# A change to a kernel

A Trainium2 kernel in Tile. Each change is traced through the code before it is run; then its result is given, and at the end why.

## The inputs

From the reference program:

~~~python
kernel_name = 'mk_gnn_resnorm_d4_gnn_r16_2a0c18'
~~~

The reference program's inputs, by name, type and shape:

~~~text
x: float32 [6250, 128]
src: int32 [100000]
dst: int32 [100000]
edge_attr_16: float32 [100000, 16]
edge_type_8: int32 [100000]
edge_weight: float32 [100000]
L0_gnn_W: float32 [128, 128]
L0_gnn_edge_w: float32 [16, 128]
L0_gnn_b: float32 [128]
L1_gnn_weight: float32 [8, 128, 128]
L1_gnn_bias: float32 [128]
L2_gnn_mlp_w1: float32 [256, 64]
L2_gnn_mlp_b1: float32 [64]
L2_gnn_mlp_w2: float32 [64, 1]
L2_gnn_mlp_b2: float32 [1]
L2_gnn_conv_w: float32 [128, 128]
L2_gnn_conv_b: float32 [128]
L3_gnn_W1: float32 [4, 128, 128]
L3_gnn_b1: float32 [4, 128]
L3_gnn_W2: float32 [4, 128, 128]
L3_gnn_b2: float32 [4, 128]
~~~

## The kernel

This version passes the check below. Parts that the changes do not touch are left out, as marked.

~~~python
from contextlib import ExitStack
import concourse.bass as bass
import concourse.tile as tile
from concourse import mybir
from concourse.masks import make_identity
from concourse._compat import with_exitstack
F32 = mybir.dt.float32
F16 = mybir.dt.float16
F8 = mybir.dt.float8e4
I32 = mybir.dt.int32
AF = mybir.ActivationFunctionType
ALU = mybir.AluOpType
AX = mybir.AxisListType
PSUM = bass.MemoryType.PSUM
DRAM = bass.MemoryType.DRAM
P = 128
N = 6250
E = 100000
D = 128
NREL = 8
HID = 64
NLAY = 4
ADIM = 16
EPS = 1e-5
NC = (E + P - 1) // P
NCP = 784
NB = 13
NPAD = NB * 512
NROW = (N + P - 1) // P * P
STEP = 8
BACK = 60
WIN = 128
NBLK = (N + P - 1) // P
NBP = 56
SB = 256
NSB = (N + SB - 1) // SB
MARG = 8
G8 = 6
CPS = SB // STEP
SLOT_MAX = 15
# ... lines 41 to 46 stand in the diff
    return min(4, (N - 512 * b + P - 1) // P)
@with_exitstack
def gnn_kernel(ctx: ExitStack, tc: tile.TileContext, I, out):
    nc = tc.nc
    const = ctx.enter_context(tc.tile_pool(name="const", bufs=1))
    res = ctx.enter_context(tc.tile_pool(name="res", bufs=1))
    dr = ctx.enter_context(tc.tile_pool(name="dr", bufs=1, space=DRAM))
    wk = ps = None
    def pool_(name, bufs=1):
        return tc.tile_pool(name=name, bufs=bufs, reuse_waits="tile")
    def psum_(name):
        return tc.tile_pool(name=name, bufs=2, space=PSUM, reuse_waits="tile")
    def dtile(shape, dt, name):
        return dr.tile(shape, dt, name=name)
    src_i = const.tile([P, NCP], I32, name="src_i")
    nc.scalar.dma_start(src_i, I["src"])
    def load(name, shape, ap, eng=None):
        t = const.tile(shape, F32, name=name)
# ... lines 65 to 70 left out
    w0 = load("w0", [P, D], I["L0_gnn_W"])
    ident = const.tile([P, P], F32, name="ident")
    make_identity(nc, ident)
    iota = const.tile([P, P], F32, name="iota")
    nc.gpsimd.iota(iota, pattern=[[1, P]], base=0, channel_multiplier=0,
                   allow_small_or_imprecise_dtypes=True)
    pid = const.tile([P, 3], F32, name="pid")
    for k, base in enumerate((0, 1, P + 1)):
        nc.gpsimd.iota(pid[:, k:k + 1], pattern=[[0, 1]], base=base, channel_multiplier=1,
                       allow_small_or_imprecise_dtypes=True)
    zlhs = const.tile([P, P], F16, name="zlhs")
    nc.vector.memset(zlhs, 0.0)
    zrhs = const.tile([P, 512], F16, name="zrhs")
    nc.vector.memset(zrhs, 0.0)
    ones = const.tile([P, P], F32, name="ones")
    nc.vector.memset(ones, 1.0)
    T0 = dtile([NROW, D], F32, "T0")
    T1 = dtile([NROW * NREL, D], F32, "T1")
    XD = dtile([NPAD, D], F32, "XD")
    TXT = dtile([NPAD, D], F32, "TXT")
# ... lines 91 to 96 stand in the diff
        return t[512 * b:512 * b + P * n, :].rearrange("(k p) w -> p k w", p=P)
    def table0(b):
        n = nblocks(b)
        xt = wk.tile([P, 512], F32, name="xt", tag="xt", bufs=3)
        nc.sync.dma_start(xt, I["xT"][:, 512 * b:512 * (b + 1)])
        pm = ps.tile([P, 4, D], F32, name="pm", tag="n")
        for k in range(n):
            nc.tensor.matmul(pm[:, k, :], xt[:, P * k:P * (k + 1)], w0, start=True, stop=True)
        o = wk.tile([P, 4, D], F32, name="o0", tag="y")
        nc.scalar.copy(o[:, :n], pm[:, :n])
# ... lines 107 to 119 left out
    def rsqrt(r, v, t):
# ... lines 121 to 124 left out
        nc.vector.tensor_scalar(t, t, -0.5, 1.5, op0=ALU.mult, op1=ALU.add)
        nc.vector.tensor_mul(r, r, t)
    def layernorm(o, y, n):
        st = wk.tile([P, 4, 6], F32, name="st")
        mv = wk.tile([P, 4, 2], F32, name="mv")
        for k in range(n):
            nc.vector.bn_stats(st[:, k, :], y[:, k, :])
        for k in range(n):
            nc.vector.bn_aggr(mv[:, k, :], st[:, k, :])
        ve = wk.tile([P, 4], F32, name="ve")
        nc.vector.tensor_scalar(ve[:, :n], mv[:, :n, 1], EPS, None, op0=ALU.add)
        r = wk.tile([P, 4], F32, name="r")
        t = wk.tile([P, 4], F32, name="t")
        rsqrt(r[:, :n], ve[:, :n], t[:, :n])
        for k in range(n):
            nc.vector.tensor_scalar(o[:, k, :], y[:, k, :], mv[:, k, 0:1], r[:, k:k + 1],
                                    op0=ALU.subtract, op1=ALU.mult)
    def res_norm(o, b, pT, x, func, bias):
        n = nblocks(b)
        sT = wk.tile([P, 512], F32, name="sT", tag="sT")
        nc.scalar.activation(sT, pT, func, bias=bias, scale=1.0)
# ... lines 146 to 148 left out
        layernorm(o, y, n)
    def cols_of(x, n):
        pt = to_cols(x, n)
        xt = wk.tile([P, 4, D], F32, name="xc", tag="sT")
        nc.scalar.copy(xt[:, :n], pt[:, :n])
        return xt
    def residual(table):
        ahead = {}
        def get(b):
            for k in (b, b + 1):
                if k < NB and k not in ahead:
                    ahead[k] = wk.tile([P, 4, D], F32, name="xr")
                    n = nblocks(k)
                    nc.scalar.dma_start(ahead[k][:, :n], rows(table, k, D))
            return ahead[b]
        return get
    def table1(b, x):
        n = nblocks(b)
        xt = cols_of(x, n)
        for k in range(n):
            o = wk.tile([P, NREL, D], F32, name="o1")
            for h in range(2):
# ... lines 171 to 174 left out
                else:
                    nc.scalar.copy(o[:, 4 * h:4 * h + 4, :], pm)
            r0 = (512 * b + P * k) * NREL
            nc.sync.dma_start(T1[r0:r0 + P * NREL, :].rearrange("(p r) w -> p r w", r=NREL), o)
    def split(o, y, scale):
        nc.scalar.activation(o[0], y, AF.Copy, scale=scale)
        nc.vector.scalar_tensor_tensor(o[1], y, scale, o[0], op0=ALU.mult, op1=ALU.subtract)
    def node0(get):
        def f(b, pT):
# ... lines 184 to 186 left out
            nc.sync.dma_start(rows(XD, b, D), o[:, :n])
            table1(b, o)
        return f
    def node1(get):
        def f(b, pT):
            n = nblocks(b)
            o = wk.tile([P, 4, D], F32, name="xo")
            res_norm(o, b, pT, get(b), AF.Relu, b1)
            nc.sync.dma_start(rows(XD, b, D), o[:, :n])
# ... lines 196 to 198 left out
            for k in range(n):
# ... lines 200 to 202 left out
                nc.scalar.copy(ot[:, k, :], pm[:, 2 * HID:2 * HID + D])
            split([AB[:, 4 * b:4 * b + n, h, :] for h in range(2)], ab[:, :n], sab[:, 0:1])
            nc.sync.dma_start(rows(TXT, b, D), ot[:, :n])
        return f
    def gather(t, table, idx):
        nc.gpsimd.indirect_dma_start(out=t, out_offset=None, in_=table,
                                     in_offset=bass.IndirectOffsetOnAxis(ap=idx, axis=0))
    touch = {}
    for c in range(NC):
# ... lines 212 to 214 left out
    def windows():
        acc = {}
        def scatter(c, lhsT, oh):
            w = STEP * c - BACK
            for b in [b for b in touch if c in (touch[b][0], touch[b][-1]) or touch[b][0] < c < touch[b][-1]]:
                if c == touch[b][0]:
                    acc[b] = ps.tile([P, 512], F32, name="acc", tag="acc")
                    nc.tensor.matmul(acc[b], zlhs, zrhs, start=True, stop=False, skip_group_check=True)
                lo, hi = max(w, 512 * b), min(w + WIN, 512 * (b + 1))
# ... lines 224 to 227 left out
    def onehot(c, weight=None):
        oh = wk.tile([P, WIN], F32, name="oh", bufs=8)
# ... lines 230 to 236 left out
    def pass0(node, gp, bg):
        sc = windows()
        for g in range(NCP // 8):
# ... lines 240 to 242 left out
            for j in range(2):
# ... lines 244 to 247 left out
                G = gp.tile([P, 4, D], F32, name="G")
# ... lines 249 to 257 left out
    def pass1(node, gp, bg):
        sc = windows()
        for c0 in range(0, NC, 4):
            bg(c0)
            cs = range(c0, min(c0 + 4, NC))
            G = gp.tile([P, 4, D], F32, name="G")
# ... lines 264 to 268 left out
    def sort(pool):
        for J in range(NSB):
            c0 = CPS * J - MARG
            k0, k1 = max(0, -c0), min(8 * G8, NCP - c0)
# ... lines 273 to 318 left out
            for g in range(ng):
                os_ = pool.tile([P, P, 8], F16, name="os", bufs=3)
                nc.vector.tensor_tensor(os_, iow[:, :P, :], sl8[:, g, None, :].to_broadcast([P, P, 8]), op=ALU.is_equal)
# ... lines 322 to 325 left out
            nc.scalar.copy(sdl[:, J, :, :NBLK], put[:, :2 * NBLK].rearrange("p (h w) -> p h w", h=2))
            yield
            pt = ps.tile([NBLK, 2, P], F32, name="ptr", tag="bg")
            for h in range(2):
                nc.tensor.matmul(pt[:, h, :], sdl[:, J, h, :NBLK], ident16, start=True, stop=True)
            sr = pool.tile([NBLK, 2, P], F16, name="sr", bufs=2)
            nc.scalar.copy(sr, pt)
            nc.sync.dma_start(SD[J].rearrange("h i s -> i h s"), sr)
            yield
    def build(pool):
        for J in range(NSB):
            ct = pool.tile([P, NBLK, SB], F8, name="ct", bufs=2)
            od = OD[P * J:P * (J + 1), :]
            tot = ps.tile([P, 512], F32, name="tot", tag="bga", bufs=1)
            nc.tensor.matmul(tot, zlhs, zrhs, start=True, stop=False, skip_group_check=True)
            for i0 in range(0, NBLK, 8):
                n = min(8, NBLK - i0)
                oh_s = pool.tile([P, P, 8], F16, name="oh_s", bufs=2)
                oh_d = pool.tile([P, SB * 8], F8, name="oh_d", bufs=3)[:, :SB * n].rearrange("p (w c) -> p w c", c=n)
                nc.vector.tensor_tensor(oh_s[:, :, :n], iow[:, :P, :n],
                                        sdl[:, J, 0, None, i0:i0 + n].to_broadcast([P, P, n]), op=ALU.is_equal)
                yield
                nc.vector.tensor_tensor(oh_d, iow[:, :, :n], sdl[:, J, 1, None, i0:i0 + n].to_broadcast([P, SB, n]),
                                        op=ALU.is_equal, saturate=False)
                nc.sync.dma_start(od[:, SB * i0:SB * (i0 + n)], oh_d.rearrange("p w c -> p (w c)"))
                yield
                for c0 in range(0, n, 2):
                    m = min(2, n - c0)
                    pc = ps.tile([P, 2, SB], F32, name="pc", tag="bg")
                    for h in range(m):
                        i = i0 + c0 + h
                        own = 0 <= i - 2 * J < 2
                        nc.tensor.matmul(pc[:, h, :], oh_s[:, :, c0 + h], oh_d[:, :, c0 + h], start=True, stop=not own)
                        if own:
                            nc.tensor.matmul(pc[:, h, P * (i - 2 * J):P * (i - 2 * J + 1)], ident16, ident16,
                                             start=False, stop=True)
                        nc.tensor.matmul(tot[:, i:i + 1], oh_s[:, :, c0 + h], ones16[:, :1], start=False, stop=False,
                                         skip_group_check=True)
                        nc.tensor.matmul(tot[:1, P:P + SB], ones16[:, :1], oh_d[:, :, c0 + h], start=False,
                                         stop=(i == NBLK - 1), skip_group_check=True)
                    nc.scalar.activation(ct[:, i0 + c0:i0 + c0 + m, :], pc[:, :m], AF.Copy, saturate=False)
                    yield
            nc.sync.dma_start(CD[P * J:P * (J + 1), :], ct.rearrange("p i w -> p (i w)"))
            nc.vector.tensor_tensor(seen[:, 0, :], seen[:, 0, :], tot[:, :NBLK], op=ALU.add)
            nc.vector.tensor_tensor(seen[:, 1, :], seen[:, 1, :], tot[:, :NBLK], op=ALU.max)
            md = pool.tile([1, 1], F32, name="md")
            nc.vector.tensor_reduce(md, tot[:1, P:P + SB], AX.X, ALU.max)
            nc.vector.tensor_tensor(stat[:, 0:1], stat[:, 0:1], md, op=ALU.max)
            yield
    def paced(gen, steps, total):
        done = 0
        def bg(c):
            nonlocal done
            while done < steps * c // total:
                done += 1
                next(gen, None)
        return bg
    def pow2(sc, u):
        nc.vector.tensor_scalar(u, u, 1.01, 2.0 ** -100, op0=ALU.mult, op1=ALU.max)
        e = wk.tile([1, 2], I32, name="se")
        nc.vector.tensor_scalar(e[:, 1:2], u.bitcast(I32), 0x7F800000, None, op0=ALU.bitwise_and)
        nc.vector.tensor_scalar(e[:, 0:1], e[:, 1:2], -1.0, float(0x7F000000), op0=ALU.mult, op1=ALU.add)
        s = wk.tile([1, 2], F32, name="sf")
        nc.vector.tensor_scalar(s[:, 0:1], e[:, 0:1].bitcast(F32), 2.0 ** 14, None, op0=ALU.mult)
        nc.vector.tensor_scalar(s[:, 1:2], e[:, 1:2].bitcast(F32), 2.0 ** -14, None, op0=ALU.mult)
        pb = ps.tile([P, 512], F32, name="psc", tag="n")
        nc.tensor.matmul(pb[:, :2], ones[:1, :], s, start=True, stop=True)
        nc.vector.tensor_copy(sc, pb[:, :2])
    def max_to_one(o, t):
        m = wk.tile([P, 1], F32, name="mx")
        nc.vector.tensor_reduce(m, t, AX.X, ALU.max)
        pt = ps.tile([P, P], F32, name="pmx", tag="n")
        nc.tensor.transpose(pt[:1, :], m, ident)
        nc.vector.tensor_reduce(o, pt[:1, :], AX.X, ALU.max)
    def scales2():
        aw = wk.tile([P, 2 * HID + D], F32, name="aw", tag="sT")
        nc.scalar.activation(aw, w2cat, AF.Abs)
        am = wk.tile([1, 2 * HID], F32, name="am")
        nc.scalar.activation(am, mb1[:1], AF.Abs)
# ... lines 405 to 407 left out
        nc.vector.scalar_tensor_tensor(u, pc[:1, :2 * HID], LNMAX, am, op0=ALU.mult, op1=ALU.add)
        v = wk.tile([1, 2], F32, name="v2")
        nc.vector.tensor_reduce(v[:, 0:1], u, AX.X, ALU.max)
        nc.vector.tensor_reduce(v[:, 1:2], pc[:1, 2 * HID:2 * HID + D], AX.X, ALU.max)
        nc.vector.tensor_scalar(v[:, 1:2], v[:, 1:2], LNMAX, None, op0=ALU.mult)
        pow2(sab, v[:, 0:1])
        pow2(sxt, v[:, 1:2])
    def bounds3():
        aw1 = wk.tile([P, NLAY, D], F32, name="aw1", tag="sT")
        aw2 = wk.tile([P, NLAY, D], F32, name="aw2", tag="y")
        ab1 = wk.tile([P, NLAY], F32, name="ab1")
        ab2 = wk.tile([1, NLAY, D], F32, name="ab2", tag="sT")
        nc.scalar.activation(aw1, w31, AF.Abs)
        nc.scalar.activation(aw2, w32, AF.Abs)
        nc.scalar.activation(ab1, b31, AF.Abs)
        nc.scalar.activation(ab2, b32r[:1], AF.Abs)
        pc = ps.tile([P, 512], F32, name="pbc", tag="n")
        for l in range(NLAY):
            nc.tensor.matmul(pc[:, l:l + 1], aw1[:, l, :], ones[:, :1], start=True, stop=True)
        cs = wk.tile([P, NLAY], F32, name="cs1")
        nc.vector.tensor_copy(cs, pc[:, :NLAY])
        pa = ps.tile([P, 4, D], F32, name="pba", tag="n")
        for l in range(NLAY):
            nc.tensor.matmul(pa[:1, l, :], cs[:, l:l + 1], aw2[:, l, :], start=True, stop=True)
        nc.vector.tensor_reduce(ca, pa[:1], AX.X, ALU.max)
        pb = ps.tile([P, 4, D], F32, name="pbb", tag="n")
        for l in range(NLAY):
            nc.tensor.matmul(pb[:1, l, :], ab1[:, l:l + 1], aw2[:, l, :], start=True, stop=True)
# ... lines 436 to 442 stand in the diff
        else:
            max_to_one(u, big)
        nc.vector.scalar_tensor_tensor(u, stat[:, 0:1], 1.0, u, op0=ALU.add, op1=ALU.mult)
        nc.vector.tensor_mul(u, u, ca[:, l:l + 1])
        nc.vector.tensor_add(u, u, cbx[:, l:l + 1])
        pow2(sc, u)
    def halves(pool, J, h, name, pids):
        bc = pool.tile([P, len(h), NBLK * P], F16, name="bc", bufs=2)
        a = SD[J]
        nc.sync.dma_start(bc, bass.AP(tensor=a.tensor, offset=a.offset, ap=[[0, P], [1, len(h) * NBLK * P]]))
        for i0, i1 in ((0, 24), (24, NBLK)):
            ts = []
            for k, (hk, q) in enumerate(pids):
                t = pool.tile([P, 25, P], F16, name=f"{name}{k}", bufs=2)
                nc.vector.tensor_scalar(t[:, :i1 - i0].rearrange("p i s -> p (i s)"), bc[:, hk, P * i0:P * i1],
                                        pid[:, q:q + 1], None, op0=ALU.is_equal)
                ts.append(t)
            yield i0, i1, ts
    def edge_weights(pool):
        dg = [ps.tile([16, 13, 2, 16], F32, name=f"dg{k}", tag=f"dg{k}", bufs=1) for k in range(2)]
        for J in range(NSB):
            for i0, i1, (st, o0, o1) in halves(pool, J, (0, 1), "oh", ((0, 1), (1, 1), (1, 2))):
                for g0 in range(i0, i1, 8):
                    n = min(8, i1 - g0)
                    ph = ps.tile([P, 8, HID], F32, name="ph", tag="h", bufs=4)
                    for k in range(n):
                        i = g0 + k
                        parts = [(st, i, 0), (o0, 2 * J, HID)] + ([(o1, 2 * J + 1, HID)] if 2 * J + 1 < NBLK else [])
                        for q, (t, blk, f) in enumerate(parts):
                            for h in range(2):
                                nc.tensor.matmul(ph[:, k, :], t[:, i - i0, :], AB[:, blk, h, f:f + HID],
                                                 start=(q == 0 and h == 0), stop=(q == len(parts) - 1 and h == 1))
                    g = wk.tile([P, 8, HID], F32, name="ge")
# ... lines 476 to 482 stand in the diff
        for k, (j0, j1) in enumerate(((0, 13), (13, NSB))):
            nc.vector.tensor_reduce(dw[:, j0:j1, :], dg[k][:, :j1 - j0].rearrange("p j h l -> p j l h"), AX.X, ALU.add)
        nc.sync.dma_start(DEG[0].rearrange("(j h l) -> h j l", h=16, l=16), dw)
        dgr = pool.tile([NBLK, P], F32, name="dgr")
        nc.sync.dma_start(dgr, DEG[0, :NBLK * P].rearrange("(i p) -> i p", p=P))
        nc.vector.tensor_scalar(dgr, dgr, 1.0, None, op0=ALU.add)
        dr_, dt = pool.tile([NBLK, P], F32, name="dr_"), pool.tile([NBLK, P], F32, name="dt")
        rsqrt(dr_, dgr, dt)
        pt = ps.tile([P, 512], F32, name="pdt", tag="n")
        nc.tensor.transpose(pt[:, :NBLK], dr_, ident[:NBLK, :NBLK])
        for h in range(2):
            nc.vector.tensor_scalar(dinv[:, h, :], pt[:, :NBLK], sxt[:, h:h + 1], None, op0=ALU.mult)
    def degrees(pool, dg, J0):
        nc.scalar.activation(ew[:, J0:J0 + ZB, :], zed[:, J0:J0 + ZB, :], AF.Sigmoid, bias=mb2, scale=1.0)
        e2 = pool.tile([P, 2, ZB, NBP], F16, name="e2")
        split([e2[:, h] for h in range(2)], ew[:, J0:J0 + ZB, :], 1.0)
        def each(t):
            return t.rearrange("p (g c) -> p g c", c=8)[:, :, None, :].to_broadcast([P, NBP // 8, 16, 8])
        tab = iow[:, None, :16, :].to_broadcast([P, NBP // 8, 16, 8])
        for J in range(J0, J0 + ZB):
            dh = pool.tile([P, NBP // 8, 16, 8], F16, name="dh", bufs=2)
            nc.vector.tensor_tensor(dh, tab, each(dpart[:, 0, J, :]), op=ALU.is_equal)
            dl = pool.tile([P, 3, NBP // 8, 16, 8], F16, name="dl", bufs=2)
            nc.vector.tensor_tensor(dl[:, 2], tab, each(dpart[:, 1, J, :]), op=ALU.is_equal)
# ... lines 507 to 511 left out
    def messages(pool):
        tx = pool.tile([P, NBLK, 2, D], F16, name="tx")
        get, getx = residual(TXT), residual(XD)
        late = []
        def prepare(i):
            xr = get(i // 4)
            split([tx[:, i, h, :] for h in range(2)], xr[:, i % 4, :], dinv[:, 0, i:i + 1])
        def later():
            while late:
                late.pop(0)()
        def scatter(acc, od, i0, n, gs, w, first):
            def f():
                for k in range(n):
                    i = i0 + k
                    g, c = i // 8, i % 8
                    m = min(8, NBLK - 8 * g)
                    oh = od[:, SB * 8 * g:SB * (8 * g + m)].rearrange("p (w c) -> p w c", c=m)[:, :w, c]
                    for h in range(2):
                        nc.tensor.matmul(acc[:, :w], gs[:, h, k, :], oh, start=(first and k == 0 and h == 0), stop=False)
            return f
        def finish(J, acc, w):
            def f():
                kb = w // P
                for k in range(kb):
                    for h in range(2):
                        nc.tensor.matmul(acc[:, P * k:P * (k + 1)], tx[:, 2 * J + k, h, :], ident16, start=False,
                                         stop=(k == kb - 1 and h == 1))
                sT = wk.tile([P, SB], F32, name="s2")
                nc.scalar.copy(sT[:, :w], acc[:, :w])
                pt = to_rows(sT, kb)
                y = wk.tile([P, 2, D], F32, name="y2")
                for k in range(kb):
                    nc.vector.scalar_tensor_tensor(y[:, k, :], pt[:, k, :], dinv[:, 1, 2 * J + k:2 * J + k + 1], cb,
                                                   op0=ALU.mult, op1=ALU.add)
                xr = getx(J // 2)
                k0 = 2 * (J % 2)
                nc.vector.tensor_add(y[:, :kb], y[:, :kb], xr[:, k0:k0 + kb])
                o = wk.tile([P, 4, D], F32, name="xo")
# ... lines 550 to 555 stand in the diff
        for J in range(NSB):
            w = min(SB, NROW - SB * J)
            od = pool.tile([P, ODW], F8, name="od", bufs=2)
            nc.sync.dma_start(od, OD[P * J:P * (J + 1), :])
            acc = ps.tile([P, 512], F32, name="acc2", tag="acc")
            for i0, i1, (st,) in halves(pool, J, (0,), "os", ((0, 1),)):
                for g0 in range(i0, i1, 4):
                    n = min(4, i1 - g0)
                    if J == 0:
                        for i in range(g0 + 4, min(g0 + 8, NBLK)):
                            prepare(i)
                    pg = ps.tile([P, 4, D], F32, name="pg", tag="g", bufs=4)
                    for k in range(n):
# ... lines 569 to 624 stand in the diff
        zero = big.tile([P, 512], F32, name="zero")
        nc.vector.memset(zero, 0.0)
        X = [big.tile([P, 4, D], F32, name=f"X{b}") for b in range(NB)]
        XT_ = [big.tile([P, 4, D], F32, name=f"Xt{b}") for b in range(NB)]
        HT = [big.tile([P, 512], F32, name=f"Ht{b}") for b in range(NB)]
        ewt = big.tile([P, NCP], F32, name="ewt")
        degc = big.tile([P, 4 * NB], F32, name="degc")
        dv = big.tile([P, 4 * NB], F32, name="dv")
        dt = big.tile([P, 4 * NB], F32, name="dvt")
        TA = dtile([NROW, HID], F32, "TA")
        TB = dtile([NROW, HID], F32, "TB")
        TX = dtile([NROW, D], F32, "TX")
        T3 = [dtile([NROW, D], F32, f"T3_{i}") for i in range(2)]
        ACC = dtile([NPAD + P, D], F32, "ACC")
        dst_i = big.tile([P, NCP], I32, name="dst_i")
        nc.sync.dma_start(dst_i, I["dst"])
        dstf = big.tile([P, NCP], F32, name="dstf")
        nc.vector.tensor_copy(dstf, dst_i)
        di2 = big.tile([P, NCP], I32, name="di2")
        nc.vector.tensor_scalar(di2, dstf, 0.0, None, op0=ALU.max)
        lower = big.tile([P, P], F32, name="lower")
        nc.vector.tensor_scalar(lower, iota, pid[:, 0:1], None, op0=ALU.is_lt)
        trash = big.tile([P, 1], F32, name="trash")
        nc.vector.tensor_scalar(trash, pid[:, 0:1], float(TRASH), None, op0=ALU.add)
# ... lines 649 to 656 left out
        def add(i, msg):
            dc = pick(wk.tile([P, 1], F32, name="g_dc"), dstf[:, bass.ds(i, 1)], F32)
            pd = ps.tile([P, P], F32, name="g_pd", tag="n")
            nc.tensor.transpose(pd, dc.to_broadcast([P, P]), ident)
            M = wk.tile([P, P], F32, name="g_M")
            nc.vector.tensor_scalar(M, pd, dc, None, op0=ALU.is_equal)
# ... lines 663 to 667 left out
            nc.vector.tensor_reduce(f[:, 0:1], q, AX.X, ALU.add)
            nc.vector.tensor_scalar(f[:, 1:2], f[:, 0:1], 0.0, None, op0=ALU.is_equal)
            nc.vector.scalar_tensor_tensor(f[:, 1:2], dc, 0.0, f[:, 1:2], op0=ALU.is_ge, op1=ALU.mult)
# ... lines 671 to 675 left out
            gather(A, ACC, di)
# ... lines 677 to 680 left out
        def gath(i, table, idx, w=D):
            ix = pick(wk.tile([P, 1], I32, name="g_ix"), idx[:, bass.ds(i, 1)], I32)
            G = wk.tile([P, w], F32, name=f"g_G{w}")
            gather(G, table, ix)
            return G
        def finish(node):
            for b in range(NB):
                ar = wk.tile([P, 4, D], F32, name="g_ar")
                nc.sync.dma_start(ar, ACC[512 * b:512 * (b + 1), :].rearrange("(k p) w -> p k w", p=P))
                pT = ps.tile([P, 512], F32, name="g_pT", tag="acc")
                for k in range(4):
                    nc.tensor.transpose(pT[:, P * k:P * (k + 1)], ar[:, k, :], ident)
                node(b, pT)
        def weighted(i, G, wt):
            m = wk.tile([P, D], F32, name="g_m")
            wc = pick(wk.tile([P, 1], F32, name="g_wc"), wt[:, bass.ds(i, 1)], F32)
            nc.vector.tensor_scalar(m, G, wc, None, op0=ALU.mult)
            return m
        def g_node0(b, pT):
            res_norm(X[b], b, pT, X[b], AF.Identity, b0)
            table1(b, X[b])
        def g_node1(b, pT):
            res_norm(X[b], b, pT, X[b], AF.Relu, b1)
            n = nblocks(b)
            xt = cols_of(X[b], n)
            ab = wk.tile([P, 4, D], F32, name="ab")
            for k in range(n):
# ... lines 708 to 710 left out
                nc.scalar.copy(XT_[b][:, k, :], pm[:, 2 * HID:2 * HID + D])
            nc.sync.dma_start(rows(TA, b, HID), ab[:, :n, :HID])
            nc.sync.dma_start(rows(TB, b, HID), ab[:, :n, HID:])
        def g_deg(b, a):
            n = nblocks(b)
            r = wk.tile([1, 512], F32, name="g_row")
            nc.scalar.copy(r, a[:1, :])
# ... lines 718 to 720 left out
            nc.vector.tensor_scalar(degc[:, 4 * b:4 * b + n], pd[:, :n], 1.0, None, op0=ALU.add)
        def g_node2(b, pT):
            n = nblocks(b)
            sT = wk.tile([P, 512], F32, name="sT", tag="sT")
            nc.scalar.copy(sT, pT)
# ... lines 726 to 729 left out
            for k in range(n):
                nc.vector.scalar_tensor_tensor(y[:, k, :], t[:, k, :], dv[:, 4 * b + k:4 * b + k + 1], cb,
                                               op0=ALU.mult, op1=ALU.add)
            nc.vector.tensor_add(y[:, :n], y[:, :n], X[b][:, :n])
            layernorm(X[b], y, n)
            nc.sync.dma_start(rows(T3[0], b, D), X[b][:, :n])
            pt2 = to_cols(X[b], n)
            nc.scalar.copy(HT[b][:, :P * n], pt2[:, :n].rearrange("p k w -> p (k w)"))
        def g_node3(l):
            def f(b, pT):
                n = nblocks(b)
                w = P * n
                hT = wk.tile([P, 512], F32, name="hT", tag="sT")
                nc.vector.tensor_add(hT[:, :w], pT[:, :w], HT[b][:, :w])
                p1 = ps.tile([P, 512], F32, name="p1", tag="n")
                nc.tensor.matmul(p1[:, :w], w31[:, l, :], hT[:, :w], start=True, stop=True)
                yT = wk.tile([P, 512], F32, name="yT")
                nc.scalar.activation(yT[:, :w], p1[:, :w], AF.Relu, bias=b31[:, l:l + 1], scale=1.0)
                p2 = ps.tile([P, 4, D], F32, name="p2", tag="n")
# ... lines 749 to 751 left out
                for k in range(n):
                    nc.vector.tensor_add(y[:, k, :], p2[:, k, :], b32r[:, l, :])
                if l < NLAY - 1:
                    nc.sync.dma_start(rows(T3[(l + 1) % 2], b, D), y[:, :n])
                    p3 = ps.tile([P, 512], F32, name="p3", tag="n")
                    nc.tensor.matmul(p3[:, :w], w32[:, l, :], yT[:, :w], start=True, stop=True)
                    nc.scalar.activation(HT[b][:, :w], p3[:, :w], AF.Identity, bias=b32[:, l:l + 1], scale=1.0)
                else:
                    nc.vector.tensor_add(y[:, :n], y[:, :n], X[b][:, :n])
                    o = wk.tile([P, 4, D], F32, name="of", tag="xo")
                    layernorm(o, y, n)
                    for k in range(n):
                        r0 = 512 * b + P * k
                        m = min(P, N - r0)
                        nc.sync.dma_start(out[r0:r0 + m, :], o[:m, k, :])
            return f
        for b in range(NB):
            nc.scalar.dma_start(X[b], I["x"][512 * b:512 * (b + 1), :].rearrange("(k p) w -> p k w", p=P))
        clear()
        with tc.For_i(0, NCP // 8, 1) as g:
            at = wk.tile([P, P], F32, name="g_at")
            nc.sync.dma_start(at, I["attr"][:, bass.ds(g * P, P)])
            for j in range(2):
                pe = ps.tile([P, 4, D], F32, name="g_pe", tag="e", bufs=1)
                edge_ew(at, pe, j)
                for k in range(4):
                    i = g * 8 + (4 * j + k)
                    G = gath(i, T0, src_i)
                    m = wk.tile([P, D], F32, name="g_m")
                    nc.vector.tensor_mul(m, G, pe[:, k, :])
                    add(i, m)
        finish(g_node0)
        clear()
        with tc.For_i(0, NCP, 1) as i:
            add(i, weighted(i, gath(i, T1, idx1), norm))
        finish(g_node1)
        clear()
        with tc.For_i(0, NCP, 1) as i:
            ga = gath(i, TA, src_i, HID)
            ix = pick(wk.tile([P, 1], I32, name="g_ix2"), di2[:, bass.ds(i, 1)], I32)
            gb = wk.tile([P, HID], F32, name="g_gb")
            gather(gb, TB, ix)
# ... lines 794 to 800 left out
            nc.vector.tensor_reduce(z, q, AX.X, ALU.add)
            w = wk.tile([P, 1], F32, name="g_w")
            nc.scalar.activation(w, z, AF.Sigmoid, bias=mb2, scale=1.0)
            nc.vector.tensor_copy(ewt[:, bass.ds(i, 1)], w)
            m = wk.tile([P, D], F32, name="g_m")
            nc.vector.tensor_scalar(m, ones, w, None, op0=ALU.mult)
            add(i, m)
        finish(g_deg)
        rsqrt(dv[:, :NBLK], degc[:, :NBLK], dt[:, :NBLK])
        for b in range(NB):
            n = nblocks(b)
            for k in range(n):
                nc.vector.tensor_scalar(XT_[b][:, k, :], XT_[b][:, k, :], dv[:, 4 * b + k:4 * b + k + 1], None,
                                        op0=ALU.mult)
            nc.sync.dma_start(rows(TX, b, D), XT_[b][:, :n])
        clear()
        with tc.For_i(0, NCP, 1) as i:
            add(i, weighted(i, gath(i, TX, src_i), ewt))
        finish(g_node2)
        for l in range(NLAY):
            clear()
            with tc.For_i(0, NCP, 1) as i:
                add(i, gath(i, T3[l % 2], src_i))
            finish(g_node3(l))
    phase0 = ExitStack()
    ps = phase0.enter_context(psum_("ps0"))
    gp = phase0.enter_context(pool_("gp", 4))
    wk = phase0.enter_context(pool_("w0", 2))
    for b in range(NB):
        table0(b)
    norm = const.tile([P, NCP], F32, name="norm")
    nc.scalar.dma_start(norm, I["nrm"])
    rel = const.tile([P, NCP], F32, name="rel")
    idx1 = const.tile([P, NCP], I32, name="idx1")
    rel16 = const.tile([P, NCP], F16, name="rel16")
    hi16 = const.tile([P, NCP], F16, name="hi16")
    lo16 = const.tile([P, NCP], F16, name="lo16")
    cnt = const.tile([P, 1], F32, name="cnt")
    with pool_("chk") as ck:
# ... lines 840 to 844 left out
        nc.gpsimd.iota(wbase, pattern=[[STEP, NCP]], base=-BACK, channel_multiplier=0,
                       allow_small_or_imprecise_dtypes=True)
        nc.vector.tensor_sub(rel, dst_i, wbase)
        nc.vector.scalar_tensor_tensor(idx1, src_i, float(NREL), typ_i, op0=ALU.mult, op1=ALU.add)
        nc.vector.tensor_copy(rel16, rel)
        part = ck.tile([P, NCP], I32, name="part")
        nc.vector.tensor_scalar(part, src_i, 7, None, op0=ALU.arith_shift_right)
        nc.vector.tensor_scalar(hi16, part, 1.0, None, op0=ALU.add)
        part2 = ck.tile([P, NCP], I32, name="part2")
        nc.vector.tensor_scalar(part2, src_i, P - 1, None, op0=ALU.bitwise_and)
        nc.vector.tensor_scalar(lo16, part2, 1.0, None, op0=ALU.add)
        inw = ck.tile([P, NCP], F32, name="inw")
        in2 = ck.tile([P, NCP], F32, name="in2")
        nc.vector.tensor_scalar(inw, rel, 0.0, None, op0=ALU.is_ge)
        nc.vector.scalar_tensor_tensor(in2, rel, float(WIN - 1), inw, op0=ALU.is_le, op1=ALU.mult)
        nc.vector.tensor_reduce(cnt, in2, AX.X, ALU.add)
    iow = const.tile([P, SB, 8], F16, name="iow")
    nc.gpsimd.iota(iow, pattern=[[1, SB], [0, 8]], base=1, channel_multiplier=0,
                   allow_small_or_imprecise_dtypes=True)
    ramp = const.tile([P, 8 * G8], F16, name="ramp")
    nc.gpsimd.iota(ramp, pattern=[[STEP, 8 * G8]], base=1 - BACK - STEP * MARG, channel_multiplier=0,
# ... lines 866 to 871 stand in the diff
    nc.vector.tensor_scalar(tri, iota, pid[:, 0:1], None, op0=ALU.is_ge)
    late = const.tile([P, 2 * 8 * G8], F16, name="late")
    nc.vector.memset(late[:, :8 * G8], 0.0)
    nc.vector.memset(late[:, 8 * G8:], 1.0)
    ewm = const.tile([P, 8, D], F32, name="ewm")
    nc.vector.memset(ewm, 0.0)
    for g in range(8):
        nc.sync.dma_start(ewm[ADIM * g:ADIM * (g + 1), g, :], I["L0_gnn_edge_w"])
    b0 = column("b0", I["L0_gnn_b"])
    w1r = load("w1r", [P, NREL, D], I["L1_gnn_weight"].rearrange("r i o -> i r o"))
    b1 = column("b1", I["L1_gnn_bias"])
    w2cat = const.tile([P, 2 * HID + D], F32, name="w2cat")
# ... lines 884 to 886 left out
    mb1 = const.tile([P, 2 * HID], F32, name="mb1")
# ... lines 888 to 890 left out
    mw2 = const.tile([P, 8, HID], F32, name="mw2")
# ... lines 892 to 895 left out
    w31 = load("w31", [P, NLAY, D], I["L3_gnn_W1"].rearrange("l i o -> i l o"))
    w32 = load("w32", [P, NLAY, D], I["L3_gnn_W2"].rearrange("l i o -> i l o"))
    b31 = const.tile([P, NLAY], F32, name="b31")
    b32 = const.tile([P, NLAY], F32, name="b32")
    b32r = const.tile([P, NLAY, D], F32, name="b32r")
    a1, a2 = I["L3_gnn_b1"], I["L3_gnn_b2"]
    with nc.allow_non_contiguous_dma(reason="biases as columns"):
        for l in range(NLAY):
            nc.sync.dma_start(b31[:, l:l + 1], bass.AP(tensor=a1.tensor, offset=a1.offset + l * D, ap=[[1, P], [1, 1]]))
            nc.sync.dma_start(b32[:, l:l + 1], bass.AP(tensor=a2.tensor, offset=a2.offset + l * D, ap=[[1, P], [1, 1]]))
    nc.sync.dma_start(b32r, bass.AP(tensor=a2.tensor, offset=a2.offset, ap=[[0, P], [D, NLAY], [1, D]]))
    sdl = res.tile([P, NSB, 2, NBP], F16, name="sdl")
    nc.vector.memset(sdl, 0.0)
    zed = res.tile([P, NSB, NBP], F32, name="zed")
    nc.vector.memset(zed, 0.0)
    ew = res.tile([P, NSB, NBP], F32, name="ew")
    dpart = res.tile([P, 2, NSB, NBP], F16, name="dpart")
    dinv = res.tile([P, 2, NBLK], F32, name="dinv")
    seen = res.tile([P, 2, NBLK], F32, name="seen")
    nc.vector.memset(seen, 0.0)
    stat = res.tile([1, 8], F32, name="stat")
# ... lines 917 to 924 stand in the diff
    with pool_("sort") as pool:
        gen = sort(pool)
        pass0(node0(residual(I["x"])), gp, paced(gen, 630, NC))
        for _ in gen:
            pass
    phase0.close()
    abp = ExitStack()
    AB = abp.enter_context(pool_("ab")).tile([P, NBLK, 2, D], F16, name="AB")
    with psum_("ps1") as ps, pool_("gp1", 4) as gp, pool_("w1", 2) as wk, pool_("build") as pool:
        scales2()
        gen = build(pool)
        pass1(node1(residual(XD)), gp, paced(gen, 950, NC))
        for _ in gen:
            pass
        bounds3()
        fin = wk.tile([P, 2], F32, name="fin", bufs=1)
        nc.vector.tensor_reduce(fin[:, 0:1], seen[:, 0, :], AX.X, ALU.add)
# ... lines 942 to 944 left out
        nc.vector.tensor_reduce(stat[:, 1:2], cps[:1, :2], AX.X, ALU.min)
# ... lines 946 to 949 left out
        di = pool.tile([P, NSB, NBP], I32, name="di")
        nc.vector.tensor_scalar(di, sdl[:, :, 1, :], -1.0, None, op0=ALU.add)
        dq = pool.tile([P, NSB, NBP], I32, name="dq")
        nc.vector.tensor_scalar(dq, di, 4, None, op0=ALU.arith_shift_right)
        nc.vector.tensor_scalar(dpart[:, 0], dq, 1.0, None, op0=ALU.add)
        nc.vector.tensor_scalar(dq, di, 15, None, op0=ALU.bitwise_and)
        nc.vector.tensor_scalar(dpart[:, 1], dq, 1.0, None, op0=ALU.add)
    with psum_("ps2") as ps, pool_("w2", 2) as wk, pool_("two") as pool:
        edge_weights(pool)
    abp.close()
    with pool_("xp0") as xpool:
        XP = xpool.tile([P, NBLK, 2, D], F16, name="xp0")
# ... lines 962 to 973 stand in the diff
                tc.tile_pool(name="gen", bufs=2) as pool:
            general(pool, bp)
_WEIGHTS = ["L0_gnn_W", "L0_gnn_edge_w", "L0_gnn_b", "L1_gnn_weight", "L1_gnn_bias", "L2_gnn_mlp_w1", "L2_gnn_mlp_b1",
            "L2_gnn_mlp_w2", "L2_gnn_mlp_b2", "L2_gnn_conv_w", "L2_gnn_conv_b", "L3_gnn_W1", "L3_gnn_b1", "L3_gnn_W2",
            "L3_gnn_b2"]
def kernel(**inputs):
    import numpy as np
    import concourse.bacc as bacc
    from concourse.bass_utils import run_bass_kernel_spmd as run
# ... lines 983 to 988 left out
    x[:N] = a["x"]
# ... lines 990 to 992 left out
    arrays = {
        "src": by_chunk(a["src"], 0), "dst": by_chunk(a["dst"], -1), "typ": by_chunk(a["edge_type_8"], 0),
# ... lines 995 to 1000 left out
    I = {k: nc.dram_tensor(f"in_{k}_dram", v.shape, mybir.dt.from_np(v.dtype), kind="ExternalInput").ap()
         for k, v in arrays.items()}
    out = nc.dram_tensor("out_0_dram", (N, D), F32, kind="ExternalOutput").ap()
# ... lines 1004 to 1007 left out
~~~

## The check

Each version is built for the chip and then run in the instruction-level simulator with its race detector on. The run must end, and the outputs must be finite and agree with the reference within bounds. A version can fail by a data race, a semaphore race, a deadlock, NaN or inf, wrong values, a read of memory that it has not written, or a refusal by the build. The simulator fills memory that was never written with NaN and refuses most reads of bytes that still belong to an earlier tile. Tile gives a tile its slot at its first write; tiles of one tag take their slots in the order in which the code first writes them, while other ready work may be reordered; a deadlock over slots is found when the kernel is built. The race detector takes semaphore waits and drains, with what follows from them, as order. Queue order serves between TensorE's matmuls and transposes, except in the row-tile case below; on another engine it does not order a compute instruction's write after an earlier compute instruction's read, whatever the distance. It also counts as data races, when nothing orders them, two engines on one PSUM bank and 32-partition quadrant, reads included; two matmuls from different row tiles of one tiling mode into one bank and quadrant; and two Pool instructions in which different Q7 cores both read or both write the same 16 partitions, the cores being counted from each operand's start partition. A wait on an engine's compute instruction covers its earlier compute instructions. Most reads of SBUF or PSUM bytes last written under another tensor's name are refused, padding included.

## Change 1, to the kernel above

~~~diff
--- before.py
+++ after.py
@@ -41,6 +41,10 @@
 ODW = NBLK * SB
 LNMAX = 1.01 * (D - 1) ** 0.5
 S0 = 2.0 ** 11
+PN0 = 4608
+DEFER = 5
+GLAG = 24
+ZACT = 4
 ZB = 5
 TRASH = NPAD
 def nblocks(b):
@@ -91,6 +95,7 @@
     CD = dtile([NSB * P, ODW], F8, "CD")
     OD = dtile([NSB * P, ODW], F8, "OD")
     SD = dtile([NSB, 2, NBLK, P], F16, "SD")
+    TP = [dtile([NROW, 2 * D], F16, f"TP{k}") for k in range(2)]
     DEG = dtile([1, NSB * SB], F32, "DEG")
     def rows(t, b, w):
         n = nblocks(b)
@@ -436,7 +441,7 @@
         t = wk.tile([1, NLAY, D], F32, name="tb", tag="y")
         nc.vector.tensor_add(t, pb[:1], ab2)
         nc.vector.tensor_reduce(cbx, t, AX.X, ALU.max)
-    def scale3(l, sc):
+    def scale3(l, sc, big):
         u = wk.tile([1, 1], F32, name="su")
         if l == 0:
             nc.vector.memset(u, LNMAX)
@@ -476,7 +481,11 @@
                     nc.scalar.activation(g[:, :n], ph[:, :n], AF.Gelu, scale=sab[:, 1:2])
                     q = wk.tile([P, 8, HID], F32, name="gq")
                     nc.gpsimd.tensor_mul(q[:, :n], g[:, :n], mw2[:, :n])
-                    nc.vector.tensor_reduce(zed[:, J, g0:g0 + n], q[:, :n], AX.X, ALU.add)
+                    na = min(n, ZACT)
+                    for k in range(na):
+                        nc.scalar.activation(g[:, k, :], q[:, k, :], AF.Copy, accum_out=zed[:, J, g0 + k:g0 + k + 1])
+                    if n > na:
+                        nc.vector.tensor_reduce(zed[:, J, g0 + na:g0 + n], q[:, na:n], AX.X, ALU.add)
             if J % ZB == ZB - 1:
                 degrees(pool, dg, J - ZB + 1)
         dw = pool.tile([16, NSB, 16], F32, name="dw")
@@ -550,6 +559,7 @@
                 layernorm(o, y, kb)
                 nc.sync.dma_start(XD[SB * J:SB * J + w, :].rearrange("(k p) w -> p k w", p=P), o[:, :kb])
                 split([XP[:, 2 * J:2 * J + kb, h, :] for h in range(2)], o[:, :kb], S0)
+                nc.sync.dma_start(rows3(0, J, kb), XP[:, 2 * J:2 * J + kb])
             return f
         for i in range(4):
             prepare(i)
@@ -569,56 +579,132 @@
                         for h in range(2):
                             nc.tensor.matmul(pg[:, k, :], st[:, g0 + k - i0, :], tx[:, g0 + k, h, :],
                                              start=(h == 0), stop=(h == 1))
+                    gw = wk.tile([P, 4, D], F32, name="gw", bufs=3)
+                    nc.vector.tensor_tensor(gw[:, :n], pg[:, :n], ew[:, J, g0:g0 + n, None].to_broadcast([P, n, D]),
+                                            op=ALU.mult)
                     gs = pool.tile([P, 2, 4, D], F16, name="gs", bufs=4)
-                    for k in range(n):
-                        i = g0 + k
-                        split([gs[:, h, k, :] for h in range(2)], pg[:, k, :], ew[:, J, i:i + 1])
+                    nc.scalar.copy(gs[:, 0, :n], gw[:, :n])
+                    nc.gpsimd.tensor_sub(gs[:, 1, :n], gw[:, :n], gs[:, 0, :n])
                     later()
                     late.append(scatter(acc, od, g0, n, gs, w, g0 == 0))
             late.append(finish(J, acc, w))
         later()
-    def dense_layer(l, xp, xn, sc, scn, pool):
-        if l < NLAY - 1:
-            scale3(l, scn)
-        getx = residual(XD)
-        for J in range(NSB):
-            w = min(SB, NROW - SB * J)
+    def rows3(l, J, kb):
+        return TP[l % 2][SB * J:SB * J + P * kb, :].rearrange("(k p) (h w) -> p k h w", p=P, h=2)
+    def last_stage(pool, XN):
+        xp = [XP, XN]
+        tasks = []
+        step = 0
+        bigs = [wk.tile([P, NSB], F32, name=f"big{k}", bufs=1) for k in range(2)]
+        scl = [wk.tile([P, 2], F32, name=f"scl{k}", bufs=1) for k in range(2)]
+        nc.vector.memset(scl[0][:, 0:1], S0)
+        nc.vector.memset(scl[0][:, 1:2], 1.0 / S0)
+        dense = [(J, min(SB, PN0 - SB * J)) for j, J in enumerate(range((PN0 + SB - 1) // SB))]
+        chunks = [c for c in range(NC) if STEP * c - BACK + WIN > PN0]
+        nsteps = len(dense) * NBLK
+        def tick():
+            nonlocal step
+            step += 1
+            while tasks and tasks[0][0] <= step:
+                tasks.pop(0)[1]()
+        def after(n, f):
+            tasks.append((step + n, f))
+        def node(l, n0, w, acc, getx):
             kb = w // P
-            ct = pool.tile([P, NBLK, SB], F8, name="cd")
-            src = CD[P * J:P * (J + 1), :].rearrange("p (i w) -> p i w", w=SB)
-            for q in range(4):
-                i0, i1 = NBLK * q // 4, NBLK * (q + 1) // 4
-                nc.sync.dma_start(ct[:, i0:i1, :], src[:, i0:i1, :])
-            ph = ps.tile([P, 512], F32, name="ph", tag="acc")
-            for i in range(NBLK):
-                for h in range(2):
-                    nc.tensor.matmul(ph[:, :w], xp[:, i, h, :], ct[:, i, :w], start=(i == 0 and h == 0),
-                                     stop=(i == NBLK - 1 and h == 1))
-            hT = wk.tile([P, SB], F32, name="hT")
-            nc.scalar.activation(hT[:, :w], ph[:, :w], AF.Copy, scale=sc[:, 1:2])
-            p1 = ps.tile([P, 512], F32, name="p1", tag="m")
-            nc.tensor.matmul(p1[:, :w], w31[:, l, :], hT[:, :w], start=True, stop=True)
-            yT = wk.tile([P, SB], F32, name="yT")
-            nc.scalar.activation(yT[:, :w], p1[:, :w], AF.Relu, bias=b31[:, l:l + 1], scale=1.0)
-            p2 = ps.tile([P, 4, D], F32, name="p2", tag="n")
-            for k in range(kb):
-                nc.tensor.matmul(p2[:, k, :], yT[:, P * k:P * (k + 1)], w32[:, l, :], start=True, stop=True)
-            y = wk.tile([P, 2, D], F32, name="y3")
-            nc.vector.tensor_add(y[:, :kb], p2[:, :kb], b32r[:, l:l + 1, :].to_broadcast([P, kb, D]))
-            if l < NLAY - 1:
-                split([xn[:, 2 * J:2 * J + kb, h, :] for h in range(2)], y[:, :kb], scn[:, 0:1])
-                ay = wk.tile([P, SB], F32, name="ay")
-                nc.scalar.activation(ay[:, :w], y[:, :kb].rearrange("p k w -> p (k w)"), AF.Abs)
-                nc.vector.tensor_reduce(big[:, J:J + 1], ay[:, :w], AX.X, ALU.max)
-            else:
-                xr, k0 = getx(J // 2), 2 * (J % 2)
-                nc.vector.tensor_add(y[:, :kb], y[:, :kb], xr[:, k0:k0 + kb])
-                o = wk.tile([P, 4, D], F32, name="of")
-                layernorm(o, y, kb)
+            blk = n0 // P
+            hT = wk.tile([P, SB], F32, name="hT", bufs=3)
+            nc.scalar.activation(hT[:, :w], acc[:, :w], AF.Copy, scale=scl[l % 2][:, 1:2])
+            def first():
+                p1 = ps.tile([P, 512], F32, name="p1", tag="m")
+                nc.tensor.matmul(p1[:, :w], w31[:, l, :], hT[:, :w], start=True, stop=True)
+                yT = wk.tile([P, SB], F32, name="yT")
+                nc.scalar.activation(yT[:, :w], p1[:, :w], AF.Relu, bias=b31[:, l:l + 1], scale=1.0)
+                after(DEFER, lambda: second(yT))
+            def second(yT):
+                p2 = ps.tile([P, 4, D], F32, name="p2", tag="n")
                 for k in range(kb):
-                    r0 = SB * J + P * k
-                    m = min(P, N - r0)
-                    nc.sync.dma_start(out[r0:r0 + m, :], o[:m, k, :])
+                    nc.tensor.matmul(p2[:, k, :], yT[:, P * k:P * (k + 1)], w32[:, l, :], start=True, stop=True)
+                y = wk.tile([P, 2, D], F32, name="y3")
+                nc.vector.tensor_add(y[:, :kb], p2[:, :kb], b32r[:, l:l + 1, :].to_broadcast([P, kb, D]))
+                if l < NLAY - 1:
+                    xn = xp[(l + 1) % 2][:, blk:blk + kb]
+                    split([xn[:, :, h, :] for h in range(2)], y[:, :kb], scl[(l + 1) % 2][:, 0:1])
+                    nc.sync.dma_start(TP[(l + 1) % 2][n0:n0 + w, :].rearrange("(k p) (h w) -> p k h w", p=P, h=2), xn)
+                    ay = wk.tile([P, SB], F32, name="ay")
+                    nc.scalar.activation(ay[:, :w], y[:, :kb].rearrange("p k w -> p (k w)"), AF.Abs)
+                    nc.vector.tensor_reduce(bigs[l % 2][:, n0 // SB:n0 // SB + 1], ay[:, :w], AX.X, ALU.max)
+                else:
+                    xr, k0 = getx(n0 // 512), blk % 4
+                    nc.vector.tensor_add(y[:, :kb], y[:, :kb], xr[:, k0:k0 + kb])
+                    o = wk.tile([P, 4, D], F32, name="of")
+                    layernorm(o, y, kb)
+                    for k in range(kb):
+                        r0 = n0 + P * k
+                        m = min(P, N - r0)
+                        nc.sync.dma_start(out[r0:r0 + m, :], o[:m, k, :])
+            after(DEFER, first)
+        for l in range(NLAY):
+            xl = xp[l % 2]
+            getx = residual(XD)
+            ahead, accs = [], {}
+            queue = list(chunks)
+            def fetch():
+                if queue:
+                    c = queue.pop(0)
+                    G = wk.tile([P, 2, D], F16, name="G3", bufs=10)
+                    gather(G.rearrange("p h w -> p (h w)"), TP[l % 2], src_i[:, c:c + 1])
+                    ahead.append((c, G))
+            def one_chunk():
+                c, G = ahead.pop(0)
+                oh = wk.tile([P, WIN], F16, name="oh3", bufs=4)
+                nc.vector.tensor_scalar(oh, iota16, rel[:, c:c + 1], None, op0=ALU.is_equal)
+                w0 = STEP * c - BACK
+                for n0 in range(max(w0, PN0) // SB * SB, min(w0 + WIN, NROW), SB):
+                    na, nb = max(n0, PN0), min(n0 + SB, NROW)
+                    if n0 not in accs:
+                        accs[n0] = ps.tile([P, 512], F32, name="acg", tag="acg")
+                        nc.tensor.matmul(accs[n0][:, :SB], zlhs, zrhs[:, :SB], start=True, stop=False,
+                                         skip_group_check=True)
+                    lo, hi = max(w0, na), min(w0 + WIN, nb)
+                    for h in range(2):
+                        nc.tensor.matmul(accs[n0][:, lo - na:hi - na], G[:, h, :], oh[:, lo - w0:hi - w0],
+                                         start=False, stop=False, skip_group_check=True)
+                for n0 in sorted(accs):
+                    na, nb = max(n0, PN0), min(n0 + SB, NROW)
+                    if not ahead and not queue or w0 + STEP >= nb:
+                        for k in range((nb - na) // P):
+                            for h in range(2):
+                                nc.tensor.matmul(accs[n0][:, P * k:P * (k + 1)], xl[:, na // P + k, h, :], ident16,
+                                                 start=False, stop=(k == (nb - na) // P - 1 and h == 1),
+                                                 skip_group_check=True)
+                        node(l, na, nb - na, accs.pop(n0), getx)
+                fetch()
+            done = 0
+            for j, (J, w) in enumerate(dense):
+                ct = pool.tile([P, NBLK, SB], F8, name="cd")
+                src = CD[P * J:P * (J + 1), :].rearrange("p (i w) -> p i w", w=SB)
+                for q in range(4):
+                    i0, i1 = NBLK * q // 4, NBLK * (q + 1) // 4
+                    nc.sync.dma_start(ct[:, i0:i1, :], src[:, i0:i1, :])
+                ph = ps.tile([P, 512], F32, name="ph", tag="acc")
+                for i in range(NBLK):
+                    for h in range(2):
+                        nc.tensor.matmul(ph[:, :w], xl[:, i, h, :], ct[:, i, :w], start=(i == 0 and h == 0),
+                                         stop=(i == NBLK - 1 and h == 1))
+                    tick()
+                    if j == 0 and i == 2 * DEFER + 1:
+                        for _ in range(8):
+                            fetch()
+                    if j == 0 and i == 2 * DEFER + 8 and l < NLAY - 1:
+                        scale3(l, scl[(l + 1) % 2], bigs[(l + 1) % 2])
+                    m = j * NBLK + i + 1
+                    while done < len(chunks) * (m - GLAG) // (nsteps - GLAG):
+                        one_chunk()
+                        done += 1
+                node(l, SB * J, w, ph, getx)
+        while tasks:
+            step += 1
+            tick()
     def general(pool, big):
         nonlocal wk
         wk = pool
@@ -866,6 +952,8 @@
                    allow_small_or_imprecise_dtypes=True)
     ident16 = const.tile([P, P], F16, name="ident16")
     nc.vector.tensor_copy(ident16, ident)
+    iota16 = const.tile([P, P], F16, name="iota16")
+    nc.vector.tensor_copy(iota16, iota)
     ones16 = const.tile([P, P], F16, name="ones16")
     nc.vector.memset(ones16, 1.0)
     tri = const.tile([P, P], F16, name="tri")
@@ -917,8 +1005,6 @@
     nc.vector.memset(stat, 0.0)
     ca = res.tile([1, NLAY], F32, name="ca")
     cbx = res.tile([1, NLAY], F32, name="cbx")
-    big = res.tile([P, NSB], F32, name="big")
-    scl = [res.tile([P, 2], F32, name=f"scl{i}") for i in range(2)]
     sab = res.tile([P, 2], F32, name="sab")
     sxt = res.tile([P, 2], F32, name="sxt")
     bad = res.tile([1, 1], I32, name="bad")
@@ -962,12 +1048,7 @@
         with psum_("ps3") as ps, pool_("w3", 2) as wk, pool_("three") as pool:
             messages(pool)
         with psum_("ps4") as ps, pool_("w4", 2) as wk, pool_("xp1") as xpool2, pool_("cd", 3) as pool:
-            nc.vector.memset(scl[0][:, 0:1], S0)
-            nc.vector.memset(scl[0][:, 1:2], 1.0 / S0)
-            XN = xpool2.tile([P, NBLK, 2, D], F16, name="xp1")
-            for l in range(NLAY):
-                dense_layer(l, XP, XN, scl[l % 2], scl[(l + 1) % 2], pool)
-                XP, XN = XN, XP
+            last_stage(pool, xpool2.tile([P, NBLK, 2, D], F16, name="xp1"))
     flag = nc.values_load(bad, min_val=0, max_val=1)
     with tc.If(flag > 0):
         with tc.tile_pool(name="psg", bufs=2, space=PSUM) as ps, tc.tile_pool(name="big", bufs=1) as bp, \
~~~

### Trace

1. The hunks in order.
- Constants: PN0 = 4608, DEFER = 5, GLAG = 24, ZACT = 4.
- `TP`: two new DRAM tiles [6272, 256] F16.
- `scale3` takes `big` as an argument.
- `edge_weights`: up to four columns of `zed` per group come from ScalarE Copy with `accum_out`, main output into `g`.
- `finish` stores `XP` rows into `TP[0]` through `rows3`.
- `messages`: new `gw` [P,4,D] F32, bufs=3; `gs` halves from ScalarE and GpSimd.
- `dense_layer` becomes `last_stage`: dense blocks below node 4608, gathered chunks above. New tags `G3` (10), `oh3` (4), `big0/1`, `scl0/1`, PSUM tag `acg`; deferred `first` and `second`.
- `iota16` is added; `big` and `scl` leave `res`.

2. `zed`. Groups start at 0, 8, 16 (n = 8) and 24, 32, 40 (n = 8), 48 (n = 1). With n = 8 ScalarE fills columns g0..g0+3 and VectorE g0+4..g0+7. With n = 1, na = 1 and the reduce is skipped. All 49 columns are written. `g[:, k, :]` is overwritten after `gpsimd.tensor_mul` read it; the Copy reads `q`, which that multiply writes, so it waits on it. The `accum_out` operand is a [P,1] F32 SBUF slice. Whether the builder resets the accumulator per instruction is not in the printed lines.

3. `gw` and `gs`. The multiply takes one PSUM input, `pg`, and one SBUF broadcast, which respects the one-PSUM-input rule in the Trainium skill, PSUM — Partial Sum Buffer. `pg` now has one reader engine. `tensor_sub` has only SBUF operands, all starting at partition 0, so each Q7 core keeps its own 16 partitions. Its input `gs[:, 0]` is written by the `scalar.copy` one line above. The values match the old split: high half, then remainder.

4. `TP[0]`. NSB = 25, NROW = 6272. For J = 0..23, kb = 2; for J = 24, w = 128, kb = 1, rows 6144..6271. All rows are stored, F16 to F16, so no cast is asked of the sync queue. The shapes [P, kb, 2, D] agree on both sides. `rows3` is defined after `messages` but before the call.

5. PSUM in `ps4`. Tags `acc`, `m`, `n`, `acg`, two slots of 2 KiB each: 8 banks of 8. `pow2` and `max_to_one` use tag `n`. The printed lines add no fifth tag.

6. SBUF in the last stage. `XP` and `xp1` are 25,088 bytes each and `cd` is 3 × 12,544, as before. New: `G3` 5,120, `oh3` 1,024, one more `hT` 1,024, `iota16` 256. In `w3`, `gw` adds 6,144. The total cannot be formed, since some allocations are left out.

7. Chunk list. 8c + 68 > 4608 gives c = 568..781, 214 chunks; dense has J = 0..17; nsteps = 882.
- c = 568: w0 = 4484, n0 = 4608 only, lo = 4608, hi = 4612, `oh[:, 124:128]`.
- Block 4608 closes when w0 + 8 >= 4864, at c = 615 (w0 = 4860). Chunk 616 has w0 = 4868, past the block, so nothing is lost.
- Block 4864 opens when w0 + 128 > 4864, at c = 600. Block 5120 opens at c = 632, after 4608 was handed to `node`. At most two `acg` tiles live, matching bufs=2.
- Block 6144 has nb = 6272, w = 128; w0 + 8 >= 6272 needs c >= 791, so it closes on `not ahead and not queue` at c = 781. Block 5888 closes at c = 775.
At m = 882, done reaches 214. The zeroing matmul carries `start=True` over columns 0..255; later matmuls accumulate within those columns of its own bank.

8. One-hot values. `iota16` holds 0..127, exact in F16; `rel` is dst minus window base in F32, one pointer scalar. Equality selects the destination column. The self term uses `xl` against `ident16`, in the same scale as `TP`, since `TP` is a copy of `xn`.

9. `G3` slots. Eight tiles are fetched at step 12 of a layer; each `one_chunk` pops one and fetches one, so at most eight are outstanding against ten slots. The first chunk runs when 214·(m−24) >= 858, at m = 29, after the fetch.

10. Task order within a layer. `tasks` is popped from the front and every entry is step + 5, so it stays sorted. `second` is queued when `first` runs, and runs ten steps after `node`. Chunks come about every four steps, blocks close every 32 chunks, dense nodes every 49 steps. The two-slot tags `p1`, `yT`, `p2` are consumed within five steps; can three `yT` be live? At the layer end block 5888 closes near m = 858, then block 6144 and dense J = 17 both at m = 882. That is two `hT`, then two `yT`, which fit.

11. The layer boundary. Does layer l+1 read `xl` before layer l has written it in code order? Layer 0 ends at step S = 882 with two `first` tasks due at S+5: nodes 6144..6271 (block 48) and 4352..4607 (blocks 34, 35). In layer 1, the tick after i = 4 reaches S+5 and runs both; the `second` tasks run at S+10, the tick after i = 9. The matmuls for i = 0..9 read `xl[:, 0..9]`, written long before. Blocks 34, 35 and 48 are read at i = 34, 35, 48, after i = 9. Block 5888 finished near step 868. The suspicion closes.

12. `TP` and `bigs` at that boundary. The fetch stands at i = 11 and `scale3` at i = 18, both after i = 9. So the gathers from `TP[1]` follow its last stores. `scale3(1, scl[0], bigs[0])` reads the tile layer 0 wrote: columns 0..17 from dense nodes, 18..24 from 4608 // 256 onward, all 25. For l = 0 the `memset(u, LNMAX)` branch runs and the unwritten `bigs[1]` is not read.

13. `scl` reuse. In layer 0, `scale3` writes `scl[1]` at i = 18, before the first `second` at step 59. In layer 1 it overwrites `scl[0]`, whose last layer-0 readers are the `hT` activations at S. The deferred layer-0 `second` reads `scl[1]`, next overwritten in layer 2. `node` receives `l` and `getx` as arguments, so late closures keep their layer. `TP[0]` is overwritten by layer 1 only after all layer-0 gathers are traced.

14. Last layer residual. `getx` is now called out of order, with `xr` in two slots. Block 4608 closes at chunk 48, m = 24 + 48·858/214 ≈ 217, and asks for b = 9, prefetching 10. Dense J = 0 ran `second` at step 59: `get(0)` loaded tiles 0 and 1. J = 1 at 108 reuses 0. J = 2 at 157: `get(1)` loads tile 2 into the slot of tile 0, whose readers are done. J = 3 at 206 is the last reader of tile 1. At about step 227, `get(9)` loads tile 9, taking tile 1's slot, then tile 10. Tile 10 needs a slot held by tile 2 or tile 9. Tile 2 is read by J = 4 at 255 and J = 5 at 304.

15. Is that a cycle? Tile 10 could wait until J = 5 frees tile 2. But J = 4 calls `get(2)`, which prefetches tile 3, written after tile 10 in tag order. After J = 5, tile 10 takes the freed slot; tiles 9 and 10 are live. Tile 9 is read again by block 4864, closing at chunk 80, m ≈ 345. Tile 3 then gets that slot, and J = 6 reads it and prefetches tile 4. Tile 4 needs the slot of 3 (freed after J = 7) and gets it; tile 5 was queued by J = 8 at step 451, before block 5120 (m ≈ 474) queues tile 11. Tile 10 frees only after block 5376 (m ≈ 602). One slot remains for 4, 5, 11, 6 in that order. Tile 5 frees after J = 11; tile 11 takes it. Blocks 5120 and 5376 free tile 10, and tile 6, queued by J = 10 at step 549, takes that slot. J = 12 at 647 prefetches 7; block 5632 (m ≈ 730) comes after J = 13 frees 6. Tile 7 follows 6; tile 12 is queued at 740, tile 8 at J = 14 (745), behind 12. Tile 7 frees after J = 15, tile 11 after block 5888; 12 and 8 take those. Every reader finds its tile resident no later than its code position: tile 11 is first read at 740, tile 5 at 549 (slot freed by J = 9 at 500), tile 6 at 647 (freed at 612), tile 7 at 745 (freed at 696), tile 8 at 843.

16. Tile 8 needs a closer count. Tile 12 takes tile 7's slot after J = 15 (794) and holds it until block 6144 at the very end. Tile 8 then needs tile 11's slot, freed by `second` of block 5888 at about 868. J = 16 reads tile 8 at 833 + 10 = 843, earlier in code. Can block 5888 run first? Its `y3` is written after J = 16's `y3`, the second slot, free once J = 15 is done. Its `of` tile, though, must be first written after J = 16's `of`; the slot of tile 11 frees at the `tensor_add` with `xr`, which precedes `of`. So the add can be reordered ahead, tile 8 loads, J = 16 proceeds. Likewise tile 3: J = 6 reads at 353, and block 4864's `second` falls at about 355, just later; the same reordering frees tile 9. The `y3` slots suffice in each case.

17. Weighing. No certain fault was found. The riskiest access is `xr` with two slots under interleaved requests; it survives only because the freeing `nc.vector.tensor_add(y[:, :kb], y[:, :kb], xr[:, k0:k0 + kb])` of a later node needs just the second `y3` slot. A slot deadlock at build is the main alternative, then a space refusal. The forecast is a pass, with moderate confidence.

Verdict before the run: it passes the check (chance of passing: 57 in 100).

### Result

The version passed the check.

## Why change 1 passed

A near version produced NaN or inf:

~~~text
NonfiniteError: TP1_92 has 1280 nan elements, 3.90625% of the runs that the gather moves
~~~

From that version to this one:

~~~diff
--- before.py
+++ after.py
@@ -44,5 +44,5 @@
 PN0 = 4608
 DEFER = 5
-GLAG = 12
+GLAG = 24
 ZACT = 4
 ZB = 5
@@ -680,6 +680,4 @@
                         node(l, na, nb - na, accs.pop(n0), getx)
                 fetch()
-            for _ in range(8):
-                fetch()
             done = 0
             for j, (J, w) in enumerate(dense):
@@ -695,4 +693,7 @@
                                          stop=(i == NBLK - 1 and h == 1))
                     tick()
+                    if j == 0 and i == 2 * DEFER + 1:
+                        for _ in range(8):
+                            fetch()
                     if j == 0 and i == 2 * DEFER + 8 and l < NLAY - 1:
                         scale3(l, scl[(l + 1) % 2], bigs[(l + 1) % 2])
~~~

The weak place is the layer boundary, and the rule comes from the code: Tile draws dependencies in trace order, so a gather from `TP[l % 2]` waits only for stores traced before it. A layer ends at step 882 with two nodes still deferred, rows 4352..4607 and 6144..6271, 384 of 6272. Their `second`, which holds the `dma_start` into `TP[(l + 1) % 2]`, is traced 2 × DEFER = 10 ticks later, after i = 9 of the next layer. The line `if j == 0 and i == 2 * DEFER + 1:` puts the eight `fetch()` calls at i = 11, behind both stores.

The near version ran `for _ in range(8): fetch()` before the dense loop, ahead of those stores. The message fits: a gather moves 128 rows of 256 elements, and 1280 NaN elements are 5 rows, 5/128 = 3.90625%. These are likely edges whose source lies in the 384 unstored rows; the message does not name the rows. It names `TP1_92` because `messages` fills `TP[0]` completely, while `TP[1]` had never been written there. On a chip the early gather would likely return stale bytes (not run).

The trace in hindsight. The forecast was right. Steps 11 and 12 decided it: the last `second` tasks land after i = 9, the fetch at i = 11. Step 17 ranked `xr` as riskiest, while the near failure lay at the `TP` gather that step 12 closed. Step 15 is false in "Every reader finds its tile resident no later than its code position": tile 3 is read at 353 but its slot frees at 355, and tile 8 is read at 843 but its slot frees at 868; step 16 corrected both. The pass settles the `xr` slots, the SBUF total that step 6 could not form from left-out lines, and, for the simulator, the `accum_out` doubt of step 2.

To carry over. When a change defers a layer's stores through a task queue, count the step at which the last deferred store is traced and check that the next layer's prefetching gathers from that DRAM tile are traced after it.
